# A change to a kernel

A Trainium2 kernel in raw Bass. Each change is traced through the code before it is run; then its result is given, and at the end why.

## The inputs

From the reference program:

~~~python
kernel_name = 'mk_gnn_resnorm_d4_gnn_r16_14e615'
~~~

The reference program's inputs, by name, type and shape:

~~~text
x: float32 [3125, 128]
src: int32 [53125]
dst: int32 [53125]
edge_attr_64: float32 [53125, 64]
edge_type_4: int32 [53125]
edge_weight: float32 [53125]
node_type_3: int32 [3125]
L0_gnn_W_R: float32 [4, 256, 128]
L0_gnn_b_R: float32 [4, 128]
L0_gnn_W_Q: float32 [4, 128, 128]
L0_gnn_b_Q: float32 [4, 128]
L0_gnn_W_K: float32 [4, 128, 128]
L0_gnn_b_K: float32 [4, 128]
L0_gnn_W_V: float32 [4, 128, 128]
L0_gnn_b_V: float32 [4, 128]
L0_gnn_a_w: float32 [256, 1]
L0_gnn_a_b: float32 [1]
L1_gnn_W1: float32 [320, 128]
L1_gnn_b1: float32 [128]
L1_gnn_W2: float32 [128, 128]
L1_gnn_b2: float32 [128]
L1_gnn_Wn: float32 [128, 128]
L1_gnn_bn: float32 [128]
L1_gnn_gamma: float32 [128]
L1_gnn_beta: float32 [128]
L2_gnn_global_context: float32 [64]
L2_gnn_Wk: float32 [3, 128, 128]
L2_gnn_Wq: float32 [3, 128, 128]
L2_gnn_Wv: float32 [3, 128, 128]
L2_gnn_rel_att: float32 [8, 16, 16]
L2_gnn_rel_msg: float32 [8, 16, 16]
L2_gnn_rel_pri: float32 [8]
L2_gnn_Wa: float32 [3, 128, 128]
L2_gnn_skip: float32 [3]
L2_gnn_ln_g: float32 [128]
L2_gnn_ln_b: float32 [128]
L2_gnn_film_w: float32 [64, 256]
L2_gnn_film_b: float32 [256]
~~~

## The kernel

This version passes the check below. Parts that the changes do not touch are left out, as marked.

~~~python
from contextlib import ExitStack
import concourse.bass as bass
from concourse import mybir
from concourse.alu_op_type import AluOpType as ALU
ACT = mybir.ActivationFunctionType
AX = mybir.AxisListType
F32 = mybir.dt.float32
I32 = mybir.dt.int32
P = 128
N = 3125
D = 128
E = 53125
J = 4
GE = J * P
Q = -(-E // GE)
T = Q * J
R = 4
H, DH = 8, 16
NT = 3
REL = 64
CTX = 64
K4 = 4
# ... lines 23 to 28 left out
BUCKET = 64
NB = -(-(N + 1) // BUCKET)
U = 4
KN = 5
GN = KN * P
NG = -(-N // GN)
CH = 13
NCH = Q // CH
RING = 2 * CH
NODES = NG * GN
REACH = 64
NEAR = 16
NEAR_KEYS = NEAR * R
TCOLS = NEAR + 2
CROWS = CH * R
FIRST, LAST = 1000.0, 2000.0
READY = [E // N * GN * (g + 1) // GE + 1 for g in range(NG - 1)] + [Q - 1]
SAFE = [E // N * GN * (g + 1) // GE - 3 for g in range(NG - 1)] + [Q - 1]
def build(nc, x, src, dst, edge_attr_64, edge_type_4, edge_weight, node_type_3,
# ... lines 48 to 65 left out
    near_row = dram("group_offsets", [Q, GE])
# ... lines 67 to 72 left out
    def sb(name, shape, dt=F32):
        return top.enter_context(nc.sbuf_tensor(name, shape, dt))
    ident = sb("ident", [P, P])
# ... lines 76 to 82 left out
    through = sb("through", [H, Q + 2])
    wide = sb("wide", [1, 6], I32)
    lane = sb("lane", [P, P // WIN])
    key_lane = sb("minus_key_lane", [P, P // NEAR])
# ... lines 87 to 94 left out
    def lay_out(src_t, w_t, near_t, part_t):
        with ExitStack() as ctx:
            def tmp(name, shape, dt=F32):
                return ctx.enter_context(nc.sbuf_tensor(name, shape, dt))
            def sem(name):
                return ctx.enter_context(nc.semaphore(name))
# ... lines 101 to 304 left out
    def across(vector, n, parts=P):
        return vector.rearrange("(a n) -> a n", a=1).broadcast_to([parts, n])
    def scope(ctx, tag, slots=2):
        taken = []
        def sem(name):
            taken.append(nc.alloc_semaphore(f"{tag}_{name}"))
            return taken[-1]
# ... lines 312 to 315 left out
        return (lambda name, shape, dt=F32: ctx.enter_context(nc.sbuf_tensor(f"{tag}_{name}", shape, dt)),
                lambda name, shape: ctx.enter_context(nc.psum_tensor(f"{tag}_{name}", shape, F32)),
# ... lines 318 to 357 left out
    def hold(eng, semaphore, count):
        if not (isinstance(count, int) and count <= 0):
            eng.wait_ge(semaphore, count)
# ... lines 361 to 363 left out
        first = (g * GN + k) * step + r
# ... lines 365 to 521 left out
    def rel_layer(u_cols, agg, share, parts):
        with ExitStack() as ctx:
            tmp, psum, sem, pair = scope(ctx, "e0")
            GS, SLOTS, WS, KS, SS, AHEAD = 6, CH + 8, 3, 2, 2, CH + 8
# ... lines 526 to 564 left out
            src_in, keys_in, win_in = pair("src_in", GS), pair("keys_in", KS), pair("win_in", WS)
            links_in, cleared, set_up = sem("links_in"), sem("cleared"), sem("set_up")
            ends_laid, ends_mm, ends_out, linked, step, j_exped, weights_mm, at_nodes, joint_mm, joint_out = (sem(n) for n in
                ("ends_laid", "ends_mm", "ends_out", "linked", "step", "j_exped", "weights_mm", "at_nodes", "joint_mm", "joint_out"))
            weights_in, h_mm, negated, elu_exped, elu, with_x, stat, aggr, eps, rooted, flipped, normed = (sem(n) for n in
                ("weights_in", "h_mm", "negated", "elu_exped", "elu", "with_x", "stat", "aggr", "eps", "rooted", "flipped", "normed"))
            x_in = [sem(f"x_in{g}") for g in range(NG)]
            turned, xt_ready, tab_mm, rows_out, stored = (sem(n) for n in ("turned", "xt_ready", "tab_mm", "rows_out", "stored"))
# ... lines 573 to 575 left out
            spread_made, expanded, joined, shaped, scaled, reduced = (sem(n) for n in
                ("spread_made", "expanded", "joined", "shaped", "scaled", "reduced"))
            repeated, rows_turned, leaned, soft, exped, back_turned, attn_ready = (sem(n) for n in
                ("repeated", "rows_turned", "leaned", "soft", "exped", "back_turned", "attn_ready"))
            bounded, inverted = sem("bounded"), sem("inverted")
            node_marked, marked, distant, parted_keys, summed, added, shared, parted, tiles_told = (sem(n) for n in
# ... lines 582 to 655 left out
            def pe_program(pe, nw, early):
# ... lines 657 to 745 left out
                def last_sums(g, k):
# ... lines 747 to 757 left out
                    pe.matmul(last_tile[k], at_node[0:W, k:k + (P - 1) * KN + 1:KN], h_joint[0:W, :], start=False, stop=True,
                              skip_group_check=True).then_inc(last_mm, 1)
# ... lines 760 to 799 left out
            def act_program(act, nw, early):
                def spread_out(q, w):
                    at = nw * q + w
                    act.wait_ge(keys_in[q % KS], 16 * (q // KS + 1))
                    hold(act, spread_made, at)
                    hold(act, expanded, at - SS + 1)
                    act.activation(spread[:, at % SS, :], keys[:, q % KS, :], ACT.Abs, bias=key_lane[0:NEAR_KEYS, w:w + 1]).then_inc(parted_keys, 1)
                    act.wait_ge(parted_keys, at + 1)
                    act.activation(spread[:, at % SS, :], spread[:, at % SS, :], ACT.Relu, bias=1.0, scale=-1.0).then_inc(spread_made, 1)
# ... lines 809 to 922 left out
            def dve_program(dve, nw, early):
# ... lines 924 to 928 left out
                def lean(q):
                    dve.wait_ge(joined, q + 1)
                    dve.scalar_tensor_tensor(out=rel[:, q % SLOTS, :, :], in0=rel[:, q % SLOTS, :, :], scalar=0.2, in1=rel[:, q % SLOTS, :, :],
                                             op0=ALU.mult, op1=ALU.max).then_inc(shaped, 1)
                def scale(q):
                    dve.wait_ge(shaped, q + 1)
                    dve.tensor_tensor(gathered[:, q % GS, :, D:2 * D], rel[:, q % SLOTS, :, :], gathered[:, q % GS, :, D:2 * D], ALU.mult).then_inc(scaled, 1)
                def mark(p, w):
                    c, i = divmod(p, CH)
                    at = nw * p + w
                    hold(dve, summed, at - 1)
                    dve.wait_ge(node_marked, at + 1)
                    dve.wait_ge(attn_ready, c + 1)
                    dve.tensor_tensor(typed[:, at % 2, :, :, :], onehot[:, at % 2, :, :].unsqueeze(3).to_broadcast([P, J, TCOLS, R]),
                                      attn[:, c % 2, i, :, :].unsqueeze(2).to_broadcast([P, J, TCOLS, R]), ALU.mult).then_inc(marked, 1)
                def add(p, w, bases, tiles):
                    at = nw * p + w
                    if tiles[0] == 0:
                        dve.wait_ge(summed, at + 1)
                        dve.nop(nofuse=True)
                    for j in tiles:
                        to = bass.ds(bases[j] * R + w * NEAR_KEYS, NEAR_KEYS)
                        hold(dve, added, J * at + j)
                        dve.tensor_tensor(agg[:, to], agg[:, to], ps_a[at % 2][:, j * TCOLS * R:j * TCOLS * R + NEAR_KEYS], ALU.add).then_inc(added, 1)
                        to = bass.ds(bases[j] + w * NEAR, NEAR)
                        hold(dve, shared, J * at + j)
                        dve.scalar_tensor_tensor(out=share[:, to], in0=ps_a[at % 2][0:J * R, SHARE + j * TCOLS:SHARE + j * TCOLS + NEAR],
                                                 scalar=of_tile[:, j:j + 1], in1=share[:, to], op0=ALU.mult, op1=ALU.add).then_inc(shared, 1)
                    if w == 0 and tiles[-1] == J - 1:
                        strays = ps_a[at % 2][:, 0:SHARE].rearrange("p (j n r) -> p n r j", n=TCOLS, r=R)[:, NEAR:TCOLS, :, :]
                        dve.tensor_reduce(parts[:, 2 * p + 1:2 * p + 3, :], strays, AX.X, ALU.add).then_inc(parted, 1)
# ... lines 960 to 1064 left out
                def join_scale(g):
# ... lines 1066 to 1079 left out
                    for n in range(2):
                        a = n * (GN // 2)
                        hot = dve.tensor_scalar(at_node[:, a:a + GN // 2], iota[0:Q, 0:GN // 2], float(g * GN + a), first_s[:, 0:1], ALU.add, ALU.is_equal)
                    hot.then_inc(at_nodes, 1)
                def add_up(g):
                    dve.wait_ge(elu_exped, g + 1)
                    dve.scalar_tensor_tensor(out=y[:, :, :], in0=tiles_n, scalar=0.0, in1=h[:, :, :], op0=ALU.max, op1=ALU.add).then_inc(elu, 1)
                    dve.wait_ge(elu, g + 1)
                    dve.wait_ge(x_in[g], 16)
                    dve.scalar_tensor_tensor(out=y[:, :, :], in0=y[:, :, :], scalar=-1.0, in1=x_sb[:, g, :, :], op0=ALU.add, op1=ALU.add).then_inc(with_x, 1)
                    dve.wait_ge(with_x, g + 1)
                    stats_of(dve, y[:, :, :], stats[:, :, :], mean_var[:, :, :], var_eps[:, :], stat, aggr, eps, g + 1)
# ... lines 1092 to 1124 left out
                dve.tensor_reduce(of_tile[:, :], ident[0:J * R, 0:J * R].rearrange("p (j r) -> p j r", r=R), AX.X, ALU.add).then_inc(tiles_told, 1)
                dve.wait_ge(tiles_told, 1)
                by_type = ident[0:CROWS, 0:CROWS].rearrange("p (r i) -> p r i", i=CH)
# ... lines 1128 to 1131 left out
                if nw > 1:
                    dve.memset(onehot[:, :, :, :], 0.0).then_inc(cleared, 1)
                    dve.wait_ge(cleared, 1)
                for t, g, part in turns(early):
# ... lines 1136 to 1147 left out
                    if 0 <= t - 1 < Q:
                        lean(t - 1)
                    if sums:
                        add(p - 1, 0, bases, [1])
                    if 0 <= t - 1 < Q:
                        scale(t - 1)
                    if sums:
                        add(p - 1, 0, bases, [2, 3])
                    if nw == 1 and 0 <= p + 1 < Q:
                        mark(p + 1, 0)
# ... lines 1158 to 1175 left out
                    if part == 8:
                        add_up(g)
# ... lines 1178 to 1197 left out
                def _(dve):
                    tiles_and_spread(dve, lambda nw, early: dve_program(dve, nw, early))
# ... lines 1200 to 1224 stand in the diff
            att, msg, pri = tmp("att", [P, H, DH]), tmp("msg", [P, H, DH]), tmp("pri", [P, H])
            zeros = tmp("zeros", [P, D])
# ... lines 1227 to 1229 left out
            rows, q_rows = tmp("rows", [P, 2, KN, 2 * D]), tmp("q_rows", [P, 2, KN, D])
            stats, mean_var = tmp("stats", [P, 2, KN, 6]), tmp("mean_var", [P, 2, KN, 2])
# ... lines 1232 to 1238 stand in the diff
            stat2, aggr2, eps2, rooted2, flipped2, normed2, masked_made = (sem(n) for n in
                ("stat2", "aggr2", "eps2", "rooted2", "flipped2", "normed2", "masked_made"))
            x_turned, xt_ready, tab_mm, kv_out, q_out, pads_st = (sem(n) for n in ("x_turned", "xt_ready", "tab_mm", "kv_out", "q_out", "pads_st"))
            stored = pair("stored")
            below_made, shifted_down, by_edge_in = sem("below_made"), sem("shifted_down"), sem("by_edge_in")
            N_WEIGHTS = 9 + 2 * H
            wide_b = lambda a: a[:, :].unsqueeze(1).to_broadcast([P, KN, D])
# ... lines 1246 to 1252 stand in the diff
                return [(t, *steps.get(t, (None, None))) for t in range(at + 1)]
# ... lines 1254 to 1260 stand in the diff
                                                bass.IndirectOffsetOnAxis(ap=src_idx[:, q * J + j:q * J + j + 1], axis=0)).then_inc(src_in[q % GS], 16)
# ... lines 1262 to 1277 stand in the diff
                        sp.dma_start(lhs[0:REACH, at % WS, :], msg_window[bass.ds(base + w * REACH, REACH), :]).then_inc(win_in[at % WS], 16)
                def store(g):
# ... lines 1280 to 1286 left out
                sp.wait_ge(cleared, 4)
                for s in range(WS):
# ... lines 1289 to 1295 stand in the diff
                        late[t + 5] = g
# ... lines 1297 to 1300 left out
                    if t == 2:
                        sp.dma_start(wn[:, :], L1_gnn_Wn).then_inc(node_weights_in, 16)
                        for to, frm in ((bn, L1_gnn_bn), (gamma, L1_gnn_gamma), (beta, L1_gnn_beta)):
                            sp.dma_start(to[:, :], across(frm, D)).then_inc(node_weights_in, 16)
# ... lines 1305 to 1307 left out
                        sp.dma_start(pri[:, :], across(L2_gnn_rel_pri, H)).then_inc(node_weights_in, 16)
# ... lines 1309 to 1315 left out
                sp.wait_ge(pads_st, 16 * 4)
# ... lines 1317 to 1361 stand in the diff
                    pe.wait_ge(node_weights_in, 16 * N_WEIGHTS)
                    for n, w in enumerate((wk, wv)):
                        hold(pe, w_out, n)
                        for t in range(NT):
                            mm = pe.transpose(ps_x[:, t, :], w[:, t, :], ident[:, :])
                        mm.then_inc(w_mm, 1)
                    pe.wait_ge(w_out, 2)
                    pe.wait_ge(ready, 2)
                    for t in range(NT):
                        hold(pe, w_out, 2 + t)
                        pe.matmul(ps_r[:, 0:D], wkt[:, 0, t, :], att[:, :, :].rearrange("c h o -> c (h o)"), start=True, stop=True)
                        pe.matmul(ps_r[:, D:2 * D], wkt[:, 1, t, :], msg[:, :, :].rearrange("c h o -> c (h o)"), start=True, stop=True).then_inc(w_mm, 1)
# ... lines 1374 to 1379 stand in the diff
                def turn(at):
                    g, k = divmod(at, KN)
                    pe.wait_ge(masked_made, g + 1)
                    pe.wait_ge(w_out, 2 + NT)
                    hold(pe, xt_ready, at)
                    for t in range(NT):
                        mm = pe.transpose(ps_x[:, t, :], masked[:, g % 2, k, t, :], ident[:, :])
                    mm.then_inc(x_turned, 1)
                def project(at):
                    pe.wait_ge(xt_ready, at + 1)
                    hold(pe, q_out, at)
                    for t in range(NT):
                        mm = pe.matmul(ps_r[:, 0:C], xt[:, at % 2, t, :], w_all[:, t, :], start=(t == 0), stop=(t == NT - 1))
                    mm.then_inc(tab_mm, 1)
# ... lines 1394 to 1412 stand in the diff
                    if g is None:
# ... lines 1414 to 1417 left out
                        turn(KN * g + part - 6)
# ... lines 1419 to 1438 stand in the diff
                        act.copy(wkt[:, n, :, :], ps_x[:, 0:NT, :]).then_inc(w_out, 1)
                    act.wait_ge(node_weights_in, 16 * N_WEIGHTS)
                    for t in range(NT):
                        act.wait_ge(w_mm, 3 + t)
                        act.copy(w_all[:, t, 0:2 * D], ps_r[:, 0:2 * D]).then_inc(w_out, 1)
# ... lines 1444 to 1451 left out
                def copy_x(at):
                    act.wait_ge(x_turned, at + 1)
                    hold(act, tab_mm, at - 1)
                    act.copy(xt[:, at % 2, :, :], ps_x[:, 0:NT, :]).then_inc(xt_ready, 1)
                def table_rows(at):
# ... lines 1457 to 1459 left out
                    act.wait_ge(tab_mm, at + 1)
# ... lines 1461 to 1466 stand in the diff
                            first_root(g)
# ... lines 1468 to 1470 left out
                            table_rows(KN * g + part - 8)
# ... lines 1472 to 1486 stand in the diff
                        weights()
# ... lines 1488 to 1502 stand in the diff
                        at = nw * q + w
                        to = bass.ds(base + w * REACH, REACH)
                        dve.wait_ge(a_mm, at + 1)
                        hold(dve, added, at)
                        dve.tensor_tensor(agg1[:, to], agg1[:, to], ps_a[:, :], ALU.add).then_inc(added, 1)
                def count(n):
                    hold(dve, below_made, n - 1)
                    dve.tensor_scalar(lower[:, n % 2, :], src_t[:, :], float(BUCKET * n), 0.0, ALU.is_lt, ALU.add,
                                      accum_out=below[:, n:n + 1]).then_inc(below_made, 1)
                def weights():
                    dve.wait_ge(node_weights_in, 16 * N_WEIGHTS)
                    dve.tensor_scalar(pri[:, :], pri[:, :], DH ** -0.5, None, ALU.mult).then_inc(ready, 1)
                    for t in range(NT):
                        dve.tensor_scalar(mask[:, t, :], types[:, :, :].rearrange("p g k -> p (g k)"), float(t), None, ALU.is_equal).then_inc(masks, 1)
                    dve.wait_ge(ready, 1)
                    dve.tensor_tensor(att[:, :, :], att[:, :, :], pri[:, :].unsqueeze(2).to_broadcast([P, H, DH]), ALU.mult).then_inc(ready, 1)
                    dve.wait_ge(masks, NT)
                def update(g, half):
                    s = g % 2
                    a, b = (K4, KN) if half else (0, K4)
                    dve.wait_ge(n_mm, 2 * g + half + 1)
                    dve.tensor_tensor(r1[:, s, a:b, :], ps_n[:, 0:b - a, :], bn[:, :].unsqueeze(1).to_broadcast([P, b - a, D]), ALU.add).then_inc(n_out, 1)
# ... lines 1525 to 1559 left out
                dve.memset(agg1[:, :], 0.0).then_inc(cleared, 1)
                dve.memset(att[:, :, :], 0.0).then_inc(cleared, 1)
                dve.memset(msg[:, :, :], 0.0).then_inc(cleared, 1)
                dve.memset(zeros[:, :], 0.0).then_inc(cleared, 1)
                dve.tensor_scalar(steps_down[:, :], iota[:, :], -1.0, None, ALU.mult).then_inc(cleared, 1)
                dve.tensor_scalar(bounds[:, :], iota[:, 0:NB], float(BUCKET), None, ALU.mult).then_inc(cleared, 1)
                dve.wait_ge(cleared, 6)
                dve.wait_ge(weights_in, 16 * (WS + 3))
# ... lines 1568 to 1585 stand in the diff
                    if t == FIRST_BOUND - 2:
                        dve.tensor_scalar(bucket_i[:, :], src_idx[:, :], BUCKET.bit_length() - 1, None, ALU.arith_shift_right).then_inc(shifted_down, 1)
# ... lines 1588 to 1616 left out
    def head_and_rows(agg2, parts, below, bucket, first_bucket, bucket_base):
        with ExitStack() as ctx:
            tmp, psum, sem, pair = scope(ctx, "e2")
            ROWS = CH * H
            RING, WS = 24, 3
# ... lines 1622 to 1628 left out
            offsets, window = tmp("offsets", [P, WS, GE]), tmp("window", [P, WS, D])
# ... lines 1630 to 1638 left out
            onehot, weighted = tmp("onehot", [P, 2, J, REACH + 2]), tmp("weighted", [P, 2, J, D])
# ... lines 1640 to 1657 left out
            TU, RS, PIECE = 2 * J, 6, 4
            minus_after, renew = tmp("minus_after", [P, P]), tmp("renew", [P, NB, TU])
            inside, tally = tmp("inside", [P, 2, NB, TU]), tmp("tally", [P, 2, NB, TU])
            carry, picked = tmp("carry", [P, 2, NB]), tmp("picked", [P, NB, TU])
# ... lines 1662 to 1671 left out
            first, last, late_at = first_bucket, tmp("last", [P, Q]), tmp("late_at", [1, NG])
            ps_q = [psum(f"ps_q{s}", [P, J, D]) for s in range(2)]
            ps_c = psum("ps_c", [P, 512])
            ps_s = ps_c[0:ROWS, :].rearrange("r (j e) -> r j e", e=P)
            ps_b = ps_c[:, 0:J * ROWS].rearrange("p (j r) -> p j r", r=ROWS)
            ps_k = ps_c[:, 0:NB * TU].rearrange("p (b t) -> p b t", t=TU)
            ps_a = [psum(f"ps_a{s}", [P, 512]) for s in range(2)]
# ... lines 1679 to 1682 left out
            ps_n = [psum(f"ps_n{s}", [P, 512]) for s in range(2)]
            cleared, set_up = sem("cleared"), sem("set_up")
            win_in, offsets_in, src_in, sent = pair("win_in", WS), pair("offsets_in", WS), pair("src_in", RING), pair("sent", RING)
# ... lines 1686 to 1690 left out
            distant, spread_made, expanded, taken, reduced, weighed, marked, marked_far, summed, parted, added = (sem(n) for n in
# ... lines 1692 to 1697 left out
            weights_in, pre, sig, film_mm, h_mm, kept, blended, stat, aggr, eps, rooted, flipped, shaped = (sem(n) for n in
# ... lines 1699 to 1816 left out
            def pe_program(pe, nw, gw, early):
# ... lines 1818 to 1843 left out
                def total_up(p):
                    pe.wait_ge(weighed, p + 1)
                    for w in range(nw):
# ... lines 1847 to 1855 left out
                        for j in range(J):
                            to = ps_a[at % 2]
                            if nw == 1:
                                wide_hot, n = onehot[:, p % 2, :, :].rearrange("p j n -> p (j n)"), P if j < J - 1 else gw + 2
                                mm = pe.matmul(to[:, 0:n], weighted[:, p % 2, j, :], wide_hot[:, j * (gw + 2):j * (gw + 2) + n], start=(j == 0), stop=(j == J - 1),
                                               skip_group_check=True)
# ... lines 1862 to 1943 left out
            def act_program(act, nw, gw, early):
                number = numbers(early)
                def spread_out(n):
                    act.wait_ge(set_up, SET_UP)
                    act.wait_ge(offsets_in[n % WS], 16 * (n // WS + 1))
                    for w in range(nw):
                        at = nw * n + w
                        hold(act, expanded, at - 1)
                        act.activation(spread[0:gw, at % 2, :], offsets[0:gw, n % WS, :], ACT.Abs, bias=minus_lane[0:gw, w:w + 1]).then_inc(distant, 1)
                        act.wait_ge(distant, at + 1)
                        act.activation(spread[0:gw, at % 2, :], spread[0:gw, at % 2, :], ACT.Relu, bias=1.0, scale=-1.0).then_inc(spread_made, 1)
                def mark(p):
                    hold(act, summed, nw * (p - 1))
                    for j in range(J):
                        far = act.activation(onehot[:, p % 2, j, :], marks[:, :], ACT.Abs, bias=part_t[:, p * J + j:p * J + j + 1], scale=-1.0)
                    far.then_inc(apart_made, 1)
                    act.wait_ge(apart_made, p + 1)
                    act.activation(onehot[:, p % 2, :, :], onehot[:, p % 2, :, :], ACT.Relu, bias=1.0, scale=-1.0).then_inc(marked, 1)
# ... lines 1962 to 2012 left out
            def dve_program(dve, nw, gw, early):
# ... lines 2014 to 2020 left out
                def mark(u):
                    s = u % 2
                    hold(dve, counted, u - 1)
                    hold(dve, chosen, u - 1)
                    dve.tensor_tensor(inside[:, s, :, :], iota[:, 0:NB].unsqueeze(2).to_broadcast([P, NB, TU]),
                                      bucket[:, u * TU:(u + 1) * TU].unsqueeze(1).to_broadcast([P, NB, TU]), ALU.is_equal).then_inc(bucketed, 1)
                    dve.wait_ge(bucketed, u + 1)
                    hold(dve, carried, u)
                    dve.tensor_tensor_scan(tally[:, s, :, :].rearrange("p b t -> p (b t)"), renew[:, :, :].rearrange("p b t -> p (b t)"),
                                           inside[:, s, :, :].rearrange("p b t -> p (b t)"), 0.0, ALU.mult, ALU.add).then_inc(scanned, 1)
                    dve.wait_ge(scanned, u + 1)
                    dve.wait_ge(carried, u + 1)
                    hold(dve, counted, u)
                    dve.tensor_tensor(carry[:, (u + 1) % 2, :], carry[:, s, :], tally[:, s, :, TU - 1], ALU.add).then_inc(carried, 1)
# ... lines 2035 to 2087 left out
                def add(p):
                    base = group_base_of(dve.engine, p)
                    for w in range(nw):
                        at = nw * p + w
                        if nw > 1:
                            hold(dve, summed, at)
                            dve.tensor_tensor(far_hot[:, :, 0:gw], iota[:, w * gw:(w + 1) * gw].unsqueeze(1).to_broadcast([P, J, gw]),
                                              part_t[:, p * J:(p + 1) * J].unsqueeze(2).to_broadcast([P, J, gw]), ALU.is_equal).then_inc(marked_far, 1)
                        to = bass.ds(base + w * gw, gw)
                        dve.wait_ge(summed, at + 1)
                        hold(dve, added, at)
                        if w == 0:
                            dve.tensor_copy(parts[:, :, :].rearrange("p q n -> p (q n)")[:, 2 * p + 1:2 * p + 3], ps_a[at % 2][:, gw:gw + 2]).then_inc(parted, 1)
                        dve.tensor_tensor(agg2[:, to], agg2[:, to], ps_a[at % 2][:, 0:gw], ALU.add).then_inc(added, 1)
# ... lines 2102 to 2168 left out
                def join_shares(g):
# ... lines 2170 to 2186 left out
                    for n in range(2):
                        a = n * (GN // 2)
                        hot = dve.tensor_scalar(at_node[:, a:a + GN // 2], iota[0:Q, 0:GN // 2], float(g * GN + a), first_s[:, 0:1], ALU.add, ALU.is_equal)
# ... lines 2190 to 2367 left out
    def last_nodes(first_bucket, bucket_base):
        with ExitStack() as ctx:
            tmp, psum, sem, pair = scope(ctx, "n3")
            RS, HS, AS, SIDE, FORE = 6, 8, 4, 2 * BUCKET, 4
# ... lines 2372 to 2376 left out
            bias, y, z = (tmp(n, [P, 2, KN, D]) for n in ("bias", "y", "z"))
            stats, mean_var = tmp("stats", [P, 2, KN, 6]), tmp("mean_var", [P, 2, KN, 2])
            var_eps, root, inverse = (tmp(n, [P, 2, KN]) for n in ("var_eps", "root", "inverse"))
            ps_a = [psum(f"ps_a{s}", [P, SIDE]) for s in range(AS)]
            ps_n = [psum(f"ps_n{s}", [P, 8, D]) for s in range(2)]
            rows_in = pair("rows_in", RS)
            cleared, moved, shifted, marked, distant, marked_a, summed, added, n_mm, own_made, mixed, stat, aggr, eps, rooted, flipped, normed = (sem(n) for n in
# ... lines 2384 to 2397 left out
            def marks_of(q, nw):
# ... lines 2399 to 2445 left out
            def act_program(act, nw, early):
                def mark(q):
                    by_s = marks_of(q, nw)[1]
                    c = q // PER
                    act.wait_ge(shifted, c + 1)
                    hold(act, marked_a, by_s)
                    for j in range(J):
                        far = act.activation(distance[:, j, :], iota[:, 0:SIDE], ACT.Abs, bias=apart[:, c % AS, q % PER, j:j + 1], scale=-1.0)
                    far.then_inc(distant, 1)
                    hold(act, summed, q - HS + 1)
                    act.wait_ge(distant, by_s + 1)
                    act.activation(onehot[:, q % HS, :, :], distance[:, :, :], ACT.Relu, bias=1.0, scale=-1.0).then_inc(marked_a, 1)
# ... lines 2458 to 2471 left out
            def dve_program(dve, nw, early):
# ... lines 2473 to 2477 left out
                def mark(q, w):
                    at = nw * q + w
                    c = q // PER
                    dve.wait_ge(shifted, c + 1)
                    hold(dve, summed, at - HS + 1)
                    dve.tensor_tensor(onehot[:, at % HS, :, :], iota[:, 0:SIDE].unsqueeze(1).to_broadcast([P, J, SIDE]),
                                      apart[:, c % AS, q % PER, :].unsqueeze(2).to_broadcast([P, J, SIDE]), ALU.is_equal).then_inc(marked, 1)
                def add(q, w, base):
                    at = nw * q + w
                    to = bass.ds(base + w * SIDE, SIDE)
                    dve.wait_ge(summed, at + 1)
                    hold(dve, added, at)
                    dve.tensor_tensor(sums[:, to], sums[:, to], ps_a[at % AS][:, :], ALU.add).then_inc(added, 1)
# ... lines 2491 to 2493 left out
                def mix(g):
# ... lines 2495 to 2497 left out
                    dve.scalar_tensor_tensor(out=y[:, s, :, :], in0=ps_n[s][:, 0:KN, :], scalar=0.75,
                                             in1=bias[:, s, :, :], op0=ALU.mult, op1=ALU.add).then_inc(mixed, 1)
                    dve.wait_ge(mixed, g + 1)
# ... lines 2501 to 2510 left out
                dve.memset(sums[:, :], 0.0).then_inc(cleared, 1)
                dve.wait_ge(cleared, 1)
                if nw == 1:
                    shift(0)
                    for q in range(FORE):
                        if not by_scalar(q, nw):
                            mark(q, 0)
                for t, g, part in turns(early):
                    if nw > 1 and t < Q:
# ... lines 2520 to 2522 left out
                        for w in range(nw):
                            if w:
                                dve.wait_ge(marked, nw * t + w)
                                dve.tensor_scalar(apart[:, t // PER % AS, t % PER, :], apart[:, t // PER % AS, t % PER, :], float(SIDE), None, ALU.subtract).then_inc(moved, 1)
                                dve.wait_ge(moved, (nw - 1) * t + w)
                            mark(t, w)
                            add(t, w, base)
                    if nw == 1 and t + FORE < Q:
                        if (t + FORE) % PER == 0:
                            shift((t + FORE) // PER)
                        if not by_scalar(t + FORE, nw):
                            mark(t + FORE, 0)
# ... lines 2535 to 2553 left out
    with ExitStack() as layer0:
        agg = layer0.enter_context(nc.sbuf_tensor("agg0", [P, (N + 1 + P) * R], F32))
        share = layer0.enter_context(nc.sbuf_tensor("share", [J * R, N + 1 + P], F32))
        parts = layer0.enter_context(nc.sbuf_tensor("parts0", [P, 2 * (Q + 1), R], F32))
        u_cols = layer0.enter_context(nc.sbuf_tensor("e_cols", [CROWS, 2], F32))
        with ExitStack() as front:
            by_edge = [front.enter_context(nc.sbuf_tensor(f"first_{n}", [P, T], F32)) for n in ("src_t", "w_t", "minus_near_t", "part_t")]
# ... lines 2561 to 2563 left out
    src_t, w_t, near_t, part_t = (sb(n, [P, T]) for n in ("src_t", "w_t", "minus_near_t", "part_t"))
# ... lines 2565 to 2567 left out
    agg1 = layer1.enter_context(nc.sbuf_tensor("agg1", [P, NODES + GE], F32))
    messages(agg1, below, tile_part_t)
    layer1.close()
    with ExitStack() as layer2:
        agg2 = layer2.enter_context(nc.sbuf_tensor("agg2", [P, NODES + GE], F32))
        parts = layer2.enter_context(nc.sbuf_tensor("parts2", [P, Q + 1, 2], F32))
# ... lines 2574 to 2577 left out
def kernel(**inputs):
    import numpy as np
    import concourse.bacc as bacc
    from concourse.bass_utils import run_bass_kernel_spmd
# ... lines 2582 to 2588 stand in the diff
    build(nc, **args)
    result = run_bass_kernel_spmd(nc, [arrays], core_ids=[0])
    return result.results[0]["out_0_dram"]
~~~

## The check

Each version is built for the chip and then run in the instruction-level simulator with its race detector on. The run must end, and the outputs must be finite and agree with the reference within bounds. A version can fail by a data race, a semaphore race, a deadlock, NaN or inf, wrong values, a read of memory that it has not written, or a refusal by the build. The simulator fills memory that was never written with NaN and refuses most reads of bytes that still belong to an earlier tile. The race detector takes semaphore waits and drains, with what follows from them, as order. Queue order serves between TensorE's matmuls and transposes, except in the row-tile case below; on another engine it does not order a compute instruction's write after an earlier compute instruction's read, whatever the distance. It also counts as data races, when nothing orders them, two engines on one PSUM bank and 32-partition quadrant, reads included; two matmuls from different row tiles of one tiling mode into one bank and quadrant; and two Pool instructions in which different Q7 cores both read or both write the same 16 partitions, the cores being counted from each operand's start partition. A wait on an engine's compute instruction covers its earlier compute instructions. Most reads of SBUF or PSUM bytes last written under another tensor's name are refused, padding included.

## Change 1, to the kernel above

~~~diff
--- before.py
+++ after.py
@@ -1200,25 +1200,25 @@
     def messages(agg1, below, bucket):
         with ExitStack() as ctx:
             tmp, psum, sem, pair = scope(ctx, "e1")
-            GS, WS, HS = 6, 4, 6
+            GS, WS, HS, RH, OS = 6, 4, 6, 4, 2
             C = 3 * D
             PASSES = GE // REACH
             FIRST_BOUND = 12
             w2 = tmp("w2", [P, D])
-            b1, b2 = tmp("b1", [P, 1]), tmp("b2", [P, D])
+            b1, b2 = tmp("b1", [P, 1]), tmp("b2", [P, 1])
             gathered = tmp("gathered", [P, GS, J, D])
-            mixed = tmp("mixed", [P, HS, J, REACH + REL])
+            marks_of = tmp("marks_of", [P, HS, J, REACH])
+            offsets = tmp("offsets", [REACH, OS, GE])
             bounds, lower, bucket_i = tmp("bounds", [P, NB]), tmp("lower", [P, 2, T]), tmp("bucket_i", [P, T], I32)
             hot, steps_down = tmp("hot", [P, PASSES - 1, J, REACH]), tmp("steps_down", [P, GE])
-            lhs, rhs = tmp("lhs", [P, WS, D]), tmp("rhs", [P, 2, GE])
-            hidden, shifted, message = (tmp(n, [P, 2, J, D]) for n in ("hidden", "shifted", "message"))
-            ps_t, ps_m, ps_a = psum("ps_t", [P, J, P]), psum("ps_m", [P, J, D]), psum("ps_a", [P, REACH])
-            ps_h = [psum(f"ps_h{s}", [P, J, D]) for s in range(2)]
-            weights_in, win_in, attr_in, src_in = sem("weights_in"), pair("win_in", WS), pair("attr_in", HS), pair("src_in", GS)
-            cleared, tail_in, marked, turned, copied, sides_mm, h_mm, h_out, m_mm, biased, m_out, a_mm, added = (sem(n) for n in
-                ("cleared", "tail_in", "marked", "turned", "copied", "sides_mm", "h_mm", "h_out", "m_mm", "biased", "m_out", "a_mm", "added"))
-            full = (E - (Q - 1) * GE) // P
-            rest = E - (Q - 1) * GE - full * P
+            lhs, rhs = tmp("lhs", [P, WS, D]), tmp("rhs", [P, RH, GE])
+            first, hidden, sent, message = (tmp(n, [P, 2, J, D]) for n in ("first", "hidden", "sent", "message"))
+            ps_t = [psum(f"ps_t{s}", [P, J, P]) for s in range(2)]
+            ps_m, ps_b, ps_h, ps_a = psum("ps_m", [P, J, D]), psum("ps_b", [P, J, D]), psum("ps_h", [P, J, D]), psum("ps_a", [P, REACH])
+            weights_in, win_in, attr_in, src_in = sem("weights_in"), pair("win_in", WS), pair("attr_in", RH), pair("src_in", GS)
+            cleared, marked, distant, spread_made, sides_mm, leaned, h_mm, added_up, h_out, m_mm, m_out, b_mm, back, a_mm, added = (sem(n) for n in
+                ("cleared", "marked", "distant", "spread_made", "sides_mm", "leaned", "h_mm", "added_up", "h_out", "m_mm", "m_out", "b_mm", "back", "a_mm", "added"))
+            offsets_in = pair("offsets_in", OS)
             wn, bn, gamma, beta = tmp("wn", [P, D]), tmp("bn", [P, D]), tmp("gamma", [P, D]), tmp("beta", [P, D])
             wk, wv, wkt = tmp("wk", [P, NT, D]), tmp("wv", [P, NT, D]), tmp("wkt", [P, 2, NT, D])
             w_all = tmp("w_all", [P, NT, C])
@@ -1232,7 +1232,8 @@
             var_eps, root, inverse = (tmp(n, [P, 2, KN]) for n in ("var_eps", "root", "inverse"))
             stats2, mean_var2 = tmp("stats2", [P, 2, KN, 6]), tmp("mean_var2", [P, 2, KN, 2])
             var_eps2, root2, inverse2 = (tmp(n, [P, 2, KN]) for n in ("var_eps2", "root2", "inverse2"))
-            ps_n, ps_x, ps_r = psum("ps_n", [P, K4, D]), psum("ps_x", [P, K4, D]), psum("ps_r", [P, 512])
+            ps_n, ps_r = psum("ps_n", [P, K4, D]), psum("ps_r", [P, 512])
+            ps_x = ps_n
             node_weights_in, ready, w_mm, w_out, masks, n_mm, n_out, summed, stat, aggr, eps, rooted, flipped, normed, scaled, again = (sem(n) for n in
                 ("node_weights_in", "ready", "w_mm", "w_out", "masks", "n_mm", "n_out", "summed", "stat", "aggr", "eps", "rooted", "flipped", "normed",
                  "scaled", "again"))
@@ -1246,7 +1247,7 @@
             def turns(early):
                 steps, at = {}, -1
                 for g in range(NG):
-                    at = max(READY[g] + 5 if early and g < NG - 1 else Q + 4, at + 1)
+                    at = max(READY[g] + 6 if early and g < NG - 1 else Q + 5, at + 1)
                     for part in range(KN + 8):
                         steps[at + part] = (g, part)
                     at += KN + 7
@@ -1254,7 +1255,7 @@
             def pool_program(pool):
                 for q in range(Q):
                     hold(pool, h_mm, q - GS + 1)
-                    hold(pool, turned, q)
+                    hold(pool, h_mm, q - 1)
                     pool.nop(nofuse=True)
                     for j in range(J):
                         pool.indirect_dma_start(gathered[:, q % GS, j, :], None, msg_table,
@@ -1262,16 +1263,11 @@
             def sync_program(sp, nw, early):
                 def load(q):
                     base = group_base_of(sp.engine, q)
-                    hold(sp, sides_mm, nw * (q - HS + 1))
-                    hold(sp, a_mm, nw * (q - HS + 1))
-                    s = q % HS
-                    if q < Q - 1:
-                        sp.dma_start(mixed[:, s, :, REACH:REACH + REL], edge_attr_64[q * GE:(q + 1) * GE, :].rearrange("(j p) f -> p j f", p=P)).then_inc(attr_in[s], 16)
-                    else:
-                        sp.dma_start(mixed[0:rest, s, full, REACH:REACH + REL], edge_attr_64[E - rest:E, :]).then_inc(tail_in, 16)
-                        sp.wait_ge(tail_in, 16)
-                        sp.dma_start(mixed[:, s, 0:full, REACH:REACH + REL],
-                                     edge_attr_64[q * GE:q * GE + full * P, :].rearrange("(j p) f -> p j f", p=P)).then_inc(attr_in[s], 16)
+                    s, last = q % RH, min(GE, E - q * GE)
+                    hold(sp, distant, nw * (q - OS + 1))
+                    sp.dma_start(offsets[:, q % OS, :], near_row[q:q + 1, :].broadcast_to([REACH, GE])).then_inc(offsets_in[q % OS], 16)
+                    hold(sp, sides_mm, nw * (q - RH + 1))
+                    sp.dma_start(rhs[REACH:REACH + REL, s, 0:last], edge_attr_64[:, q * GE:q * GE + last]).then_inc(attr_in[s], 16)
                     for w in range(nw):
                         at = nw * q + w
                         hold(sp, sides_mm, at - WS + 1)
@@ -1289,7 +1285,7 @@
                     sp.dma_start(lhs[REACH:REACH + REL, s, :], L1_gnn_W1[2 * D:, :]).then_inc(weights_in, 16)
                 sp.dma_start(w2[:, :], L1_gnn_W2).then_inc(weights_in, 16)
                 sp.dma_start(b1[:, :], L1_gnn_b1.rearrange("(f a) -> f a", a=1)).then_inc(weights_in, 16)
-                sp.dma_start(b2[:, :], across(L1_gnn_b2, D)).then_inc(weights_in, 16)
+                sp.dma_start(b2[:, :], L1_gnn_b2.rearrange("(f a) -> f a", a=1)).then_inc(weights_in, 16)
                 late = {}
                 for t, g, part in turns(early):
                     if part == KN + 7:
@@ -1317,45 +1313,39 @@
                 sp.wait_ge(stored[0], 32 * (-(-NG // 2)))
                 sp.wait_ge(stored[1], 32 * (NG // 2))
             def pe_program(pe, nw, early):
-                def sides(q):
-                    s, s2 = q % HS, q % 2
-                    pe.wait_ge(attr_in[s], 16 * (q // HS + 1))
-                    pe.wait_ge(marked, q + 1)
-                    hold(pe, h_out, q - 1)
+                def first_layer(q):
+                    hold(pe, leaned, q)
                     for w in range(nw):
                         at = nw * q + w
-                        hold(pe, copied, at)
-                        for j in range(J):
-                            if w == 0:
-                                mm = pe.transpose(ps_t[:, j, :], mixed[:, s, j, :], ident[:, :])
-                            else:
-                                mm = pe.transpose(ps_t[0:REACH, j, :], hot[:, w - 1, j, :], ident[:, :])
-                        mm.then_inc(turned, 1)
-                        if nw > 1:
-                            first_layer(q, w)
-                def first_layer(q, w):
-                    at = nw * q + w
-                    k = P if w == 0 else REACH
-                    pe.wait_ge(win_in[at % WS], 16 * (at // WS + 1))
-                    pe.wait_ge(copied, at + 1)
-                    pe.matmul(ps_h[q % 2][:, :, :], lhs[0:k, at % WS, :], rhs[0:k, at % 2, :], start=(w == 0), stop=False, skip_group_check=True).then_inc(sides_mm, 1)
+                        k = P if w == 0 else REACH
+                        if w == 0:
+                            pe.wait_ge(attr_in[q % RH], 16 * (q // RH + 1))
+                        pe.wait_ge(win_in[at % WS], 16 * (at // WS + 1))
+                        pe.wait_ge(spread_made, at + 1)
+                        pe.matmul(ps_h[:, :, :], lhs[0:k, at % WS, :], rhs[0:k, q % RH, :], start=(w == 0), stop=(w == nw - 1)).then_inc(sides_mm, 1)
                 def own(q):
                     pe.wait_ge(src_in[q % GS], 16 * J * (q // GS + 1))
+                    hold(pe, added_up, q - 1)
                     for j in range(J):
-                        mm = pe.matmul(ps_h[q % 2][:, j, :], gathered[:, q % GS, j, :], ident[:, :], start=False, stop=True, skip_group_check=True)
+                        mm = pe.transpose(ps_t[q % 2][:, j, :], gathered[:, q % GS, j, :], ident[:, :])
                     mm.then_inc(h_mm, 1)
                 def send(q):
                     pe.wait_ge(h_out, q + 1)
-                    hold(pe, biased, q)
+                    hold(pe, m_out, q)
+                    pe.matmul(ps_m[:, :, :], w2[:, :], hidden[:, q % 2, :, :], start=True, stop=True).then_inc(m_mm, 1)
+                def turn_back(q):
+                    pe.wait_ge(m_out, q + 1)
+                    hold(pe, back, q)
                     for j in range(J):
-                        mm = pe.matmul(ps_m[:, j, :], hidden[:, q % 2, j, :], w2[:, :], start=True, stop=True)
-                    mm.then_inc(m_mm, 1)
+                        mm = pe.transpose(ps_b[:, j, :], sent[:, q % 2, j, :], ident[:, :])
+                    mm.then_inc(b_mm, 1)
                 def collect(q):
-                    pe.wait_ge(m_out, q + 1)
+                    pe.wait_ge(back, q + 1)
+                    pe.wait_ge(marked, q + 1)
                     for w in range(nw):
                         hold(pe, added, nw * q + w)
                         for j in range(J):
-                            picked = mixed[:, q % HS, j, 0:REACH] if w == 0 else hot[:, w - 1, j, :]
+                            picked = marks_of[:, q % HS, j, :] if w == 0 else hot[:, w - 1, j, :]
                             mm = pe.matmul(ps_a[:, :], message[:, q % 2, j, :], picked, start=(j == 0), stop=(j == J - 1))
                         mm.then_inc(a_mm, 1)
                 def weights():
@@ -1374,6 +1364,8 @@
                 def update(g, half):
                     pe.wait_ge(added, nw * (min(READY[g], Q - 1) + 1))
                     hold(pe, n_out, 2 * g + half)
+                    pe.wait_ge(w_out, 2)
+                    hold(pe, xt_ready, KN * g)
                     for k in range(K4 * half, KN if half else K4):
                         mm = pe.matmul(ps_n[:, k % K4, :], of_nodes(agg1, g, k), wn[:, :], start=True, stop=True)
                     mm.then_inc(n_mm, 1)
@@ -1394,19 +1386,21 @@
                 pe.wait_ge(weights_in, 16 * (WS + 3))
                 for t, g, part in turns(early):
                     if nw == 1:
+                        if t < Q:
+                            first_layer(t)
                         if 0 <= t - 1 < Q:
-                            first_layer(t - 1, 0)
                             own(t - 1)
-                        if t < Q:
-                            sides(t)
                         if 0 <= t - 2 < Q:
                             send(t - 2)
                         if 0 <= t - 3 < Q:
-                            collect(t - 3)
+                            turn_back(t - 3)
+                        if 0 <= t - 4 < Q:
+                            collect(t - 4)
                     elif t < Q:
-                        sides(t)
+                        first_layer(t)
                         own(t)
                         send(t)
+                        turn_back(t)
                         collect(t)
                     if t == 6:
                         weights()
@@ -1419,20 +1413,28 @@
                     if 7 <= part < KN + 7:
                         project(KN * g + part - 7)
             def act_program(act, nw, early):
-                def copy(q, w):
+                def spread_out(q, w):
                     at = nw * q + w
-                    k = P if w == 0 else REACH
-                    act.wait_ge(turned, at + 1)
-                    hold(act, sides_mm, at - 1)
-                    act.copy(rhs[0:k, at % 2, :], ps_t[0:k, :, :].rearrange("k j e -> k (j e)")).then_inc(copied, 1)
+                    if w == 0:
+                        act.wait_ge(offsets_in[q % OS], 16 * (q // OS + 1))
+                        hold(act, sides_mm, nw * (q - RH + 1))
+                    else:
+                        act.wait_ge(sides_mm, at)
+                    act.activation(rhs[0:REACH, q % RH, :], offsets[:, q % OS, :], ACT.Abs, bias=key_lane[0:REACH, w:w + 1]).then_inc(distant, 1)
+                    act.wait_ge(distant, at + 1)
+                    act.activation(rhs[0:REACH, q % RH, :], rhs[0:REACH, q % RH, :], ACT.Relu, bias=1.0, scale=-1.0).then_inc(spread_made, 1)
+                def lean(q):
+                    act.wait_ge(sides_mm, nw * (q + 1))
+                    hold(act, h_out, q - 1)
+                    act.activation(first[:, q % 2, :, :], ps_h[:, :, :], ACT.Identity, bias=b1[:, 0:1]).then_inc(leaned, 1)
                 def hide(q):
-                    act.wait_ge(h_mm, q + 1)
+                    act.wait_ge(added_up, q + 1)
                     hold(act, m_mm, q - 1)
-                    act.activation(hidden[:, q % 2, :, :], ps_h[q % 2][:, :, :], ACT.Relu, bias=b1[:, 0:1]).then_inc(h_out, 1)
+                    act.activation(hidden[:, q % 2, :, :], first[:, q % 2, :, :], ACT.Relu).then_inc(h_out, 1)
                 def send(q):
-                    act.wait_ge(biased, q + 1)
-                    hold(act, a_mm, nw * (q - 1))
-                    act.activation(message[:, q % 2, :, :], shifted[:, q % 2, :, :], ACT.Relu).then_inc(m_out, 1)
+                    act.wait_ge(m_mm, q + 1)
+                    hold(act, b_mm, q - 1)
+                    act.activation(sent[:, q % 2, :, :], ps_m[:, :, :], ACT.Relu, bias=b2[:, 0:1]).then_inc(m_out, 1)
                 def weights():
                     for n in range(2):
                         act.wait_ge(w_mm, n + 1)
@@ -1461,6 +1463,8 @@
                     act.copy(rows[:, g % 2, k, :], ps_r[:, 0:2 * D]).then_inc(kv_out, 1)
                     act.copy(q_rows[:, g % 2, k, :], ps_r[:, 2 * D:C]).then_inc(q_out, 1)
                 act.wait_ge(weights_in, 16 * (WS + 3))
+                if nw == 1:
+                    spread_out(0, 0)
                 for t, g, part in turns(early):
                     if g is not None:
                         if part == 2:
@@ -1472,15 +1476,18 @@
                         if 7 <= part < KN + 7:
                             copy_x(KN * g + part - 7)
                     if nw == 1:
+                        if t + 1 < Q:
+                            spread_out(t + 1, 0)
+                        if t < Q:
+                            lean(t)
                         if 0 <= t - 1 < Q:
                             hide(t - 1)
-                        if t < Q:
-                            copy(t, 0)
                         if 0 <= t - 2 < Q:
                             send(t - 2)
                     elif t < Q:
                         for w in range(nw):
-                            copy(t, w)
+                            spread_out(t, w)
+                        lean(t)
                         hide(t)
                         send(t)
                     if t == 6:
@@ -1488,15 +1495,18 @@
             def dve_program(dve, nw, early):
                 def mark(q):
                     hold(dve, a_mm, nw * (q - (HS if nw == 1 else 1) + 1))
-                    hold(dve, turned, nw * (q - HS + 1))
                     near = near_t[:, q * J:(q + 1) * J].unsqueeze(2).to_broadcast([P, J, REACH])
                     for w in range(1, nw):
                         dve.tensor_tensor(hot[:, w - 1, :, :], steps_down[:, w * REACH:(w + 1) * REACH].unsqueeze(1).to_broadcast([P, J, REACH]), near, ALU.is_equal)
-                    dve.tensor_tensor(mixed[:, q % HS, :, 0:REACH], steps_down[:, 0:REACH].unsqueeze(1).to_broadcast([P, J, REACH]), near, ALU.is_equal).then_inc(marked, 1)
-                def bias(q):
-                    dve.wait_ge(m_mm, q + 1)
-                    hold(dve, m_out, q - 1)
-                    dve.tensor_tensor(shifted[:, q % 2, :, :], ps_m[:, :, :], b2[:, :].unsqueeze(1).to_broadcast([P, J, D]), ALU.add).then_inc(biased, 1)
+                    dve.tensor_tensor(marks_of[:, q % HS, :, :], steps_down[:, 0:REACH].unsqueeze(1).to_broadcast([P, J, REACH]), near, ALU.is_equal).then_inc(marked, 1)
+                def add_up(q):
+                    dve.wait_ge(leaned, q + 1)
+                    dve.wait_ge(h_mm, q + 1)
+                    dve.tensor_tensor(first[:, q % 2, :, :], first[:, q % 2, :, :], ps_t[q % 2][:, :, :], ALU.add).then_inc(added_up, 1)
+                def copy_back(q):
+                    dve.wait_ge(b_mm, q + 1)
+                    hold(dve, a_mm, nw * (q - 1))
+                    dve.tensor_copy(message[:, q % 2, :, :], ps_b[:, :, :]).then_inc(back, 1)
                 def add(q):
                     base = group_base_of(dve.engine, q)
                     for w in range(nw):
@@ -1568,18 +1578,20 @@
                 dve.wait_ge(by_edge_in, 16 * 4)
                 if nw == 1:
                     mark(0)
-                    mark(1)
                 for t, g, part in turns(early):
                     if nw == 1:
-                        if t + 2 < Q:
-                            mark(t + 2)
-                        if 0 <= t - 4 < Q:
-                            add(t - 4)
-                        if 0 <= t - 2 < Q:
-                            bias(t - 2)
+                        if t + 1 < Q:
+                            mark(t + 1)
+                        if 0 <= t - 5 < Q:
+                            add(t - 5)
+                        if 0 <= t - 1 < Q:
+                            add_up(t - 1)
+                        if 0 <= t - 3 < Q:
+                            copy_back(t - 3)
                     elif t < Q:
                         mark(t)
-                        bias(t)
+                        add_up(t)
+                        copy_back(t)
                         add(t)
                     if t == 6:
                         weights()
@@ -2582,7 +2594,7 @@
     nc = bacc.Bacc("TRN2", target_bir_lowering=False, num_devices=1)
     arrays, args = {}, {}
     for name, value in inputs.items():
-        a = np.ascontiguousarray(value)
+        a = np.ascontiguousarray(value.T if name == "edge_attr_64" else value)
         arrays[f"in_{name}_dram"] = a
         args[name] = nc.dram_tensor(f"in_{name}_dram", a.shape, mybir.dt.from_np(a.dtype), kind="ExternalInput").ap()
     args["out"] = nc.dram_tensor("out_0_dram", OUT[0], mybir.dt.from_np(np.dtype(OUT[1])), kind="ExternalOutput").ap()
~~~

### Trace

1. Hunks in order.
 - Setup: RH=4, OS=2; b2 becomes [P,1]; `mixed` gives way to `marks_of`, `offsets`, and a four-slot `rhs`; `first` and `sent` replace `shifted`; ps_t gets two tensors, ps_b is new, ps_h is one; semaphores are renamed.
 - `ps_x = ps_n`.
 - turns: +6 and Q+5.
 - Pool: `turned` wait becomes `h_mm`.
 - SP: loads `offsets` from near_row and transposed attributes into rhs[64:128]; b2 comes as a column.
 - PE: first_layer, own, send, turn_back, collect; two waits in update.
 - ACT: spread_out, lean, hide, send.
 - DVE: mark, add_up, copy_back, and a new loop order.
 - Host: edge_attr_64 is transposed.

2. PSUM. ps_t0, ps_t1, ps_m, ps_b, ps_h, ps_a, ps_n and ps_r make eight tensors. The old set was also eight, with ps_a [P,64] in the middle, and it fitted. The Trainium skill (PSUM) gives eight 2 KiB banks, and [P,4,128] fp32 is one. This fits.

3. SBUF. marks_of is 6144 bytes against 12288 for mixed; offsets adds 4096, rhs adds 4096, the fourth [P,2,J,D] tensor adds 8·128·4 = 4096, and b2 drops 508. The net is +5636 bytes. The total cannot be formed because tensors are left out. The printed large ones in this scope (gathered 12288, agg1 14848, rows 10240, q_rows 5120, hot 7168, and the edge buffers) stay far below 208 KiB. No overflow is shown.

4. Can the one-hot rows built by ACT be wrong? `|offset + key_lane|`, then relu(1−d), is 1 only at equality. key_lane is [P, P//NEAR] = [P,8], used in layer 0 with 64 rows for windows stepping NEAR_KEYS=64 (`bases[j] * R + w * NEAR_KEYS`), so column w must be −(p+64w). REACH is also 64 and PASSES is 512/64=8, so all eight columns exist. near_row feeds [Q,GE] offsets; its writer and sign are in left-out lines. near_t is compared with steps_down = −iota, so it is the negative of the offset, and the name "group_offsets" without minus agrees.

5. rhs slots. For q=4, slot 0, SP holds sides_mm at nw·1, so the matmul of q=0 has finished. spread_out(4,0) holds the same count. For w≥1 it waits `sides_mm, at`, the previous window. In place, Relu waits distant at+1. PE waits attr_in[0] at 16·2, win_in, and spread_made at+1. Rows 0:64 belong to ACT and 64:128 to the DMA, so they do not overlap. With w>0, k=64 reads only the ACT rows. Closed.

6. Last group: E−103·512 = 389, so columns 389:512 of slot 3 are not loaded. Are they unwritten? q=99 used slot 3 with 512 columns, so they hold finite attributes under the name rhs. Their messages count only if marks_of or, for w≥1, hot names them; the marks come from near_t as before, and the old tail also carried stale rows (5 onward of j=3). Closed.

7. offsets: load(q) holds distant at nw(q−1), which means all Abs reads of q−2. ACT waits offsets_in[q%2] at 16(q//2+1), and the next increment comes only after those reads. One DMA in flight per semaphore. Closed, as is attr_in by sides_mm.

8. Values along the pipe. ps_h = lhs.T @ rhs is [feature, edge]; lean adds b1 per feature. own transposes gathered [edge, feature] to [feature, edge]; add_up adds one PSUM operand, which is legal for VectorE. ReLU gives hidden. `pe.matmul(ps_m, w2, hidden)` is w2.T @ hidden, the transpose of the old product. b2 is per partition, now a feature, so the column load matches. turn_back restores [edge, feature], and collect uses it as lhsT as before. The values match.

9. Slot reuse.
 - ps_h: PE holds leaned q.
 - ps_t[q%2]: holds added_up q−1, so q−2 was read.
 - first: ACT holds h_out q−1; hide(q−2) had waited for added_up, so both ACT and DVE accesses are past.
 - hidden: m_mm q−1.
 - ps_m: m_out q.
 - sent: b_mm q−1.
 - ps_b: back q.
 - message: a_mm nw(q−1).
 - marks_of: a_mm nw(q−5), the reader of q−6.
 - hot: a_mm nw·q.
 - gathered: h_mm q−5, now read only by the own transposes.
 At q=2, each wait names group 0's last reader. All close.

10. Deadlock, nw=1, turn t=10. PE first_layer(10) needs lean(9) and spread(10), both from ACT turn 9. own(9) needs added_up 8. send(8) needs hide(8), from turn 9. turn_back(7) needs ACT send(7), from turn 9. collect(6) needs copy_back(6) from turn 9 and add(5), DVE turn 10. DVE mark(11) needs a_mm 6, which is collect(5); add(5) needs collect(5), PE turn 9; add_up(9) needs lean(9) and own(9); copy_back(7) needs turn_back(7). ACT lean(10) needs first_layer(10); hide(9) needs add_up(9). No cycle. Pool q=10 needs h_mm 9, own(8), which asks for gather 8 and added_up 7.
 First trip: spread_out(0,0) before the loop needs only SP's load(0), which has no positive hold. Last: add(103) at t=108, and the node tail starts at Q+5=109.
 For nw=8 the order is spread/first_layer window by window, lean, own, add_up, hide, send, turn_back, copy_back, collect with add; each waits on a completed predecessor.

11. Early updates: group 0 starts at turn 22+6=28; PE has issued collect(24), and `added` must reach 23, given by add(22) at DVE turn 27. Closed.

12. `ps_x = ps_n`: can TensorE write transposes while DVE reads ps_n? turn(at) waits masked_made g+1. masked is derived from the update after both n_out increments; its producing lines are left out, but it needs r1 of all KN. Can update(g+1,0) overwrite a transpose ACT has not copied? It holds xt_ready KN(g+1), all copies of group g. The weight transposes at t=6 are read by two ACT copies, and update waits w_out 2. DVE reads only after n_mm, so ACT and DVE are ordered through PE. The last copy_x of a group is at part 11, before the next group's part 0, so no cycle.

13. Other operands: the gathered, sent and weight transposes are fp32 into PSUM. Identity and Relu read PSUM on ScalarE, which is allowed. The broadcast DRAM source repeats only on the source side. The [64,512] attribute load has contiguous rows. Whether a left-out line reads edge_attr_64 in the old layout, or near_row unwaited, cannot be seen; the one printed user is changed together with the host transpose.

14. Forecast: no fault follows from the printed lines. The riskiest access is the shared ps_n/ps_x bank, closed by `hold(pe, xt_ready, KN * g)`, `pe.wait_ge(w_out, 2)` and the masked_made wait. Remaining risk lies in near_row's contents, key_lane and the masked producer, all in omitted lines. A pass is expected.

Verdict before the run: it passes the check (chance of passing: 84 in 100).

### Result

The version passed the check. It also gave the right result on a Trainium2 chip.

## Why change 1 passed

A near version failed with a data race:

~~~text
PsumBankConflict: PSUM bank conflict (core 0): PE WRITE(e1_ps_r) and the earlier DVE READ(e1_ps_r) both use PSUM bank 7, partitions 0-31, and nothing orders them: the earlier instruction is DVE instruction #1868 and engine PE is only synchronized with DVE instructions through #1866.
Prior Instruction I-157767 : DVE TensorTensor out=[dt.float32@agg1_set:R[DVE_tmp_157770][[3712, 128], [1, 64]]] in=[dt.float32@agg1_set:R[DVE_tmp_157770][[3712, 128], [1, 64]], dt.float32@e1_ps_r_set+384:[[512, 128], [1, 64]]] op=AluOpType.add  update:S[e1_added]++1
[cut]
~~~

From that version to this one (the hunks that bear on the fault; 2 others are left out):

~~~diff
--- before.py
+++ after.py
@@ -1215,6 +1215,5 @@
             first, hidden, sent, message = (tmp(n, [P, 2, J, D]) for n in ("first", "hidden", "sent", "message"))
             ps_t = [psum(f"ps_t{s}", [P, J, P]) for s in range(2)]
-            ps_m, ps_b = psum("ps_m", [P, J, D]), psum("ps_b", [P, J, D])
-            ps_h = [psum(f"ps_h{s}", [P, J, D]) for s in range(2)]
+            ps_m, ps_b, ps_h, ps_a = psum("ps_m", [P, J, D]), psum("ps_b", [P, J, D]), psum("ps_h", [P, J, D]), psum("ps_a", [P, REACH])
             weights_in, win_in, attr_in, src_in = sem("weights_in"), pair("win_in", WS), pair("attr_in", RH), pair("src_in", GS)
             cleared, marked, distant, spread_made, sides_mm, leaned, h_mm, added_up, h_out, m_mm, m_out, b_mm, back, a_mm, added = (sem(n) for n in
@@ -1235,5 +1234,5 @@
             var_eps2, root2, inverse2 = (tmp(n, [P, 2, KN]) for n in ("var_eps2", "root2", "inverse2"))
             ps_n, ps_r = psum("ps_n", [P, K4, D]), psum("ps_r", [P, 512])
-            ps_x, ps_a = ps_n, ps_r[:, C:C + REACH]
+            ps_x = ps_n
             node_weights_in, ready, w_mm, w_out, masks, n_mm, n_out, summed, stat, aggr, eps, rooted, flipped, normed, scaled, again = (sem(n) for n in
                 ("node_weights_in", "ready", "w_mm", "w_out", "masks", "n_mm", "n_out", "summed", "stat", "aggr", "eps", "rooted", "flipped", "normed",
@@ -1316,5 +1315,5 @@
             def pe_program(pe, nw, early):
                 def first_layer(q):
-                    hold(pe, leaned, q - 1)
+                    hold(pe, leaned, q)
                     for w in range(nw):
                         at = nw * q + w
@@ -1348,5 +1347,5 @@
                         for j in range(J):
                             picked = marks_of[:, q % HS, j, :] if w == 0 else hot[:, w - 1, j, :]
-                            mm = pe.matmul(ps_a, message[:, q % 2, j, :], picked, start=(j == 0), stop=(j == J - 1))
+                            mm = pe.matmul(ps_a[:, :], message[:, q % 2, j, :], picked, start=(j == 0), stop=(j == J - 1))
                         mm.then_inc(a_mm, 1)
                 def weights():
@@ -1516,5 +1515,5 @@
                         dve.wait_ge(a_mm, at + 1)
                         hold(dve, added, at)
-                        dve.tensor_tensor(agg1[:, to], agg1[:, to], ps_a, ALU.add).then_inc(added, 1)
+                        dve.tensor_tensor(agg1[:, to], agg1[:, to], ps_a[:, :], ALU.add).then_inc(added, 1)
                 def count(n):
                     hold(dve, below_made, n - 1)
~~~

PSUM packing was the easiest place to break. Six edge tensors (two `ps_t`, `ps_m`, `ps_b`, `ps_h`, `ps_a`) plus `ps_n` and `ps_r` fill all eight banks only because `ps_x = ps_n` and one `ps_h` serves every group.

The near version kept two `ps_h` and put `ps_a` in `ps_r[:, C:C + REACH]`, with C = 384. The message shows exactly that: DVE reads `e1_ps_r_set+384` for the `agg1` add while PE writes `e1_ps_r` in bank 7. Apart from `collect`, which writes `ps_a` there, PE's printed `ps_r` writers are `weights()` and `project`; the cut message does not say which. `project` holds `q_out`, the ACT copies, and no wait on `added`. `collect` waits `added`, but only before its own matmuls, so a `ps_r` write issued after it can meet the DVE add. The columns are disjoint, but the rule from the check and the PSUM skill page is bank × quadrant.

Here `ps_a` has its own bank. Its writer waits `hold(pe, added, nw * q + w)`, and its reader waits `dve.wait_ge(a_mm, at + 1)`. The price, a single `ps_h`, is paid by `hold(pe, leaned, q)`: ACT has read group q−1 before PE overwrites it. The remaining sharing, `ps_n` with `ps_x`, is guarded by `w_out`, `xt_ready` and `masked_made`.

The trace in hindsight. The forecast was right. Steps 2, 9 and 12 decided it: eight banks, slot reuse, and the shared `ps_n`.

Step 9 is false in "At q=2, each wait names group 0's last reader": `ps_h` holds `leaned` at 2, which covers group 1's reader, and `ps_m` and `ps_b` likewise hold `m_out` and `back` at 2. The slot-reuse holds for `gathered` and, with nw = 1, for `marks_of` have count −3 and issue no wait. With nw > 1, `mark` holds `a_mm` at nw·q, not at the nw(q−5) that the step gives for `marks_of`.

Step 9 also leaves out `ps_a`, the tensor that failed in the near version; its `added` and `a_mm` waits were used only for progress in steps 10 and 11.

Steps 4 and 12 rested on left-out lines for `near_row`, `key_lane` and the producer of `masked`; the pass in the simulator and on the chip settles these for the tested inputs.

To carry over. When PSUM tensors are merged to free a bank, list every engine that touches each shared bank, disjoint columns included, and find the wait that orders each pair. Where double buffering is dropped, check that the writer's wait now covers the immediately preceding group's reader.
